# A change to a kernel

A Trainium2 kernel in raw Bass. Each change is traced through the code before it is run; then its result is given, and at the end why.

## The inputs

The reference program's inputs, by name, type and shape:

~~~text
x: float32 [6250, 256]
src: int32 [100000]
dst: int32 [100000]
L0_gnn_W1: float32 [256, 512]
L0_gnn_b1: float32 [512]
L0_gnn_W2: float32 [512, 256]
L0_gnn_b2: float32 [256]
L0_ffn_Wr: float32 [256, 8]
L0_ffn_br: float32 [8]
L0_ffn_W1: float32 [8, 256, 256]
L0_ffn_b1: float32 [8, 256]
L0_ffn_g1: float32 [8, 256]
L0_ffn_be1: float32 [8, 256]
L0_ffn_m1: float32 [8, 256]
L0_ffn_v1: float32 [8, 256]
L0_ffn_W2: float32 [8, 256, 256]
L0_ffn_b2: float32 [8, 256]
L0_ffn_g2: float32 [8, 256]
L0_ffn_be2: float32 [8, 256]
L0_ffn_m2: float32 [8, 256]
L0_ffn_v2: float32 [8, 256]
L0_ffn_Wo: float32 [8, 256, 256]
L0_ffn_bo: float32 [8, 256]
~~~

## The kernel

This version passes the check below. Parts that the changes do not touch are left out, as marked.

~~~python
import itertools
from contextlib import ExitStack
import concourse.bass as bass
from concourse import mybir
F32 = mybir.dt.float32
F16 = mybir.dt.float16
I32 = mybir.dt.int32
ALU = mybir.AluOpType
ACT = mybir.ActivationFunctionType
AX = mybir.AxisListType
ENG = mybir.EngineType
P = 128
N = 6250
D = 256
KD = D // P
HID = 512
KH = HID // P
E_EDGES = 100000
EX = 8
BINS = -(-N // P)
LAST = N - (BINS - 1) * P
NPAD = BINS * P
EP, EF = 125, 800
EDGE_ROWS = [(0, 112), (112, 13)]
SW = 1024
NBLK = SW // P
# ... lines 27 to 32 left out
NENT = BOUND
# ... lines 34 to 95 left out
WS = 64.0
BN_NAMES = ["b1", "g1", "be1", "m1", "v1", "b2", "g2", "be2", "m2", "v2"]
def build(nc, x, src, dst, gW1, gb1, gW2, gb2, Wr, br, bn, W1, W2, Wo, bo, out):
    xn_dram = nc.dram_tensor("xn_hilo", (NPAD, 2 * D), F16, kind="Internal").ap()
    x_dram = nc.dram_tensor("x_whole_bins", (NPAD, D), F32, kind="Internal").ap()
    with ExitStack() as ctx:
        def sb(name, shape, dt):
            return ctx.enter_context(nc.sbuf_tensor(name, shape, dt))
        def ps(name, shape, dt=F32):
            return ctx.enter_context(nc.psum_tensor(name, shape, dt))
        def sem(name):
            return ctx.enter_context(nc.semaphore(name))
        acc = sb("acc", [P, BINS, D], F32)
# ... lines 109 to 119 left out
        W12 = sb("W12", [P, KD, D], F32)
# ... lines 121 to 124 left out
        bns = sb("bns", [P, 2, 2 * EX], F32)
        bnt = sb("bnt", [P, 2, 2 * EX], F32)
        ident = sb("ident", [P, P], F32)
# ... lines 128 to 133 left out
        h1 = sb("h1", [P, 2, 2, KD, GT * P], F16)
        h2 = sb("h2", [P, 2, 2, KD, GT * P], F16)
# ... lines 136 to 148 left out
        wh = sb("wh", [P, GT, EX], F16)
        w3 = sb("w3", [P, GT, 3 * EX], F32)
        wT = sb("wT", [3 * EX, GT * P], F16)
        lowrow = sb("lowrow", [3 * EX, 2], F32)
        bolow = sb("bolow", [3 * EX, D], F32)
# ... lines 154 to 159 stand in the diff
        xrs = sb("xrs", [P, BINS], F32)
        epsln = sb("epsln", [P, 1], F32)
        epsbn = sb("epsbn", [P, 1], F32)
        ones = sb("ones", [P, P], F32)
        negd = sb("negd", [P, P], F32)
        cmat = sb("cmat", [P, P], F32)
        nid = sb("nid", [P, P], F16)
        wid = sb("wid", [P, P], F32)
# ... lines 168 to 170 left out
        pcoli = sb("pcoli", [P, NBLK], I32)
        pcol = sb("pcol", [P, NBLK], F32)
        iri = sb("iri", [P, P], I32)
        bcol = sb("bcol", [P, 1], F32)
        prm = sb("prm", [2 * EX, 10, P], F32)
# ... lines 176 to 184 left out
        b1c = sb("b1c", [P, KH], F32)
        wst = h2[:].rearrange("p q a k n -> p (q a k n)").bitcast(F32).rearrange(
            "p (s k n) -> p s k n", s=4, k=KD)
# ... lines 188 to 197 left out
        Mm = gb32[:, 2 * NENT:3 * NENT]
        bk = hT[:].rearrange("p k n -> p (k n)")[:, 0:NENT]
        prw = gb32[0:2 * EX, 4 * NENT:4 * NENT + 8 * P].rearrange("p (l q n) -> p l q n", l=2, q=4)
        yt32 = yT[:].rearrange("p q a k n -> p (q a k n)").bitcast(F32)
# ... lines 202 to 208 stand in the diff
        xt32 = xt[:].rearrange("p a t d -> p (a t d)")
        nsx = xt32.bitcast(F16).rearrange("p (s d) -> p s d", s=8)
        gw1 = xt32[:, 0:KD * HID].rearrange("p (k n) -> p k n", k=KD)
# ... lines 212 to 217 stand in the diff
        PT = ps("PT", [P, 2, 512])
        PN = ps("PN", [P, 2, D])
        PL = ps("PL", [P, 2, D])
        SHARED = (PN, PL, PT[:, 1, :].rearrange("p (a d) -> p a d", a=2))
        PQ = PT[:, 0, :]
# ... lines 223 to 229 stand in the diff
            "oh_ready", "select", "own", "nmr_ready", "max_ready", "bo_split", "ent_done", "acc_done",
            "xt_in0", "xt_in1", "xb_ready", "x2_ready", "sd_ready", "y_ready",
# ... lines 232 to 238 stand in the diff
        place_of = {u: i for i, u in enumerate(users)}
        third = {}
        for st in range(EX * G):
            for h in range(halves_of(st)):
# ... lines 243 to 246 left out
            return third[x, halves_of(x) - 1]
        def product(n):
            return PT[:, n % 2, :].rearrange("p (a d) -> p a d", a=2)
        def xT(n):
# ... lines 251 to 265 stand in the diff
            return SHARED[place_of[user] % len(SHARED)]
        turn_at = []
        block = ctx.enter_context(nc.Block())
        NW = 3 * EX + 1
# ... lines 270 to 276 left out
        def _(sp):
            for r, n in EDGE_ROWS:
                sp.dma_start(edges[r:r + n, 0, :], src.rearrange("(p n) -> p n", p=EP)[r:r + n, :]).then_inc(
                    s["edges_in"], 16)
                sp.dma_start(edges[r:r + n, 1, :], dst.rearrange("(p n) -> p n", p=EP)[r:r + n, :]).then_inc(
                    s["edges_in"], 16)
            sp.wait_ge(s["mem0"], 1)
            for c in range(4):
                sp.dma_start(acc[:, 12 * c:12 * c + 12, :], x[12 * c * P:(12 * c + 12) * P, :].rearrange(
                    "(t p) d -> p t d", p=P)).then_inc(s["x_in"], 16)
            sp.dma_start(acc[0:LAST, BINS - 1, :], x[(BINS - 1) * P:N, :]).then_inc(s["x_in"], 16)
            sp.dma_start(gw1, gW1.rearrange("(k p) n -> p k n", p=P)).then_inc(s["gnnw_in"], 16)
            sp.dma_start(gw2, gW2.rearrange("(k p) n -> p k n", p=P)).then_inc(s["gnnw_in"], 16)
            for j, a in enumerate(bn):
                sp.dma_start(prm[:, j, :], a.rearrange("e (k p) -> (e k) p", p=P)).then_inc(s["small_in"], 16)
            for i in range(3):
                sp.dma_start(bosb[i * EX:(i + 1) * EX, :], bo).then_inc(s["small_in"], 16)
            sp.dma_start(br1[:], br.rearrange("(a n) -> a n", a=1)).then_inc(s["small_in"], 16)
            sp.dma_start(b2r[:], gb2.rearrange("(a n) -> a n", a=1)).then_inc(s["small_in"], 16)
            with nc.allow_non_contiguous_dma(reason="512 biases, once"):
                sp.dma_start(b1c[:], gb1.rearrange("(c p) -> p c", p=P)).then_inc(s["small_in"], 16)
            sp.wait_ge(s["x_in"], 16 * 5)
            for c in range(4):
                sp.dma_start(x_dram[12 * c * P:(12 * c + 12) * P, :].rearrange("(t p) d -> p t d", p=P),
                             acc[:, 12 * c:12 * c + 12, :]).then_inc(s["x_stored"], 16)
            sp.dma_start(x_dram[(BINS - 1) * P:NPAD, :], acc[:, BINS - 1, :]).then_inc(s["x_stored"], 16)
# ... lines 303 to 315 stand in the diff
                sp.wait_ge(s["xnhi_ready"], n + 1)
                sp.wait_ge(s["xnlo_ready"], n + 1)
                sp.dma_start(xn_dram[2 * n * P:(2 * n + w) * P, :].rearrange("(t p) d -> p t d", p=P),
                             nsx[:, 2 * (n % 4):2 * (n % 4) + w, :]).then_inc(s[f"nst_stored{n % 4}"], 16)
            load_weights(range(4, W_EARLY))
            sp.wait_ge(s["x_stored"], 16 * 5)
            sp.wait_ge(s["ord_ready"], 1)
            sp.wait_ge(s["prep_pe"], 3)
            for i in range(4):
                sp.wait_ge(s[f"nst_stored{i}"], 16 * ((TWOS - 1 - i) // 4 + 1))
            def load_x(g):
# ... lines 327 to 329 left out
                for i in range(GS[g]):
                    sp.dma_start(xt[:, g % 2, i, :], x_dram[bass.ds(b[i] * P, P), :]).then_inc(s[f"xt_in{g % 2}"], 16)
            def store(g):
                _, b = nc.values_load_multi_w_load_instructions(
                    ordi[0:1, FIRST[g]:FIRST[g + 1]], engines=[ENG.SP], min_val=0, max_val=BINS - 1,
                    skip_runtime_bounds_check_because=IN_RANGE)
                sp.wait_ge(s["y3_added"], all_thirds(EX * g + EX - 1))
# ... lines 337 to 344 stand in the diff
                    sp.wait_ge(s[f"out{g % 2}"], loads_upto(g))
                    load_x(g + 2)
            for g in (G - 2, G - 1):
                sp.wait_ge(s[f"out{g % 2}"], loads_upto(g))
        @block.gpsimd
        def _(pool):
# ... lines 351 to 354 left out
            pool.memset(acc[:, BINS - 1, :], 0.0).then_inc(s["mem0"], 1)
            step(pool.memset(ident[:], 0.0))
            step(pool.iota(pidx[:], pattern=[[0, 1]], base=0, channel_multiplier=1))
            step(pool.iota(iri[:], pattern=[[1, P]], base=0, channel_multiplier=0))
            step(pool.iota(pcoli[:], pattern=[[1, NBLK]], base=0, channel_multiplier=NBLK))
            step(pool.memset(ones[:], 1.0))
            step(pool.memset(epsln[:], EPS_LN))
            step(pool.memset(epsbn[:], EPS_BN))
# ... lines 363 to 381 left out
            def bias(ins):
# ... lines 383 to 394 left out
            for i in range(4):
                pool.wait_ge(s[f"nst_stored{i}"], 16 * ((TWOS - 1 - i) // 4 + 1))
# ... lines 397 to 405 left out
        def _(act):
            act.wait_ge(s["edges_in"], 32 * len(EDGE_ROWS))
            nc.scalar.activation(srcf[0:EP, :], edges[0:EP, 0, :], ACT.Copy).then_inc(s["srcf_ready"], 1)
            act.wait_ge(s["srcf_ready"], 1)
            act.wait_ge(s["consts"], 20)
            counted = iter(range(BINS + 1))
            def count(n):
                for b in itertools.islice(counted, n):
                    if b:
                        act.wait_ge(s["counted"], b)
                    nc.scalar.activation(junk[0:EP, :], srcf[0:EP, :], ACT.Sign, bias=cntb[0:EP, b:b + 1],
                                         accum_out=cnt[0:EP, b:b + 1]).then_inc(s["counted"], 1)
# ... lines 418 to 432 stand in the diff
                for i, t in enumerate(twos(n)):
                    nc.scalar.activation(acc[:, t, :], product(n)[:, i, :], ACT.Copy,
                                         scale=xrs[:, t:t + 1]).then_inc(s["acc_set"], 1)
                if n >= 4:
                    act.wait_ge(s[f"nst_stored{n % 4}"], 16 * (n // 4))
                act.wait_ge(s["acc_set"], twos(n)[-1] + 1)
                w = len(twos(n))
                nc.scalar.activation(nsx[:, 2 * (n % 4):2 * (n % 4) + w, 0:D], acc[:, 2 * n:2 * n + w, :],
                                     ACT.Copy).then_inc(s["xnhi_ready"], 1)
            def projected_low(n):
                act.wait_ge(s["xnd_done"], n + 1)
                w = len(twos(n))
                nc.scalar.activation(nsx[:, 2 * (n % 4):2 * (n % 4) + w, D:2 * D], PN[:, 0:w, :],
# ... lines 446 to 495 stand in the diff
                if late is not None:
                    weight_low(late)
                late = n if by_pe(n) else None
            if late is not None:
                weight_low(late)
            def deviation(g):
                act.wait_ge(s["var_ready"], g + 1)
                nc.scalar.activation(sd[:, 0:GS[g]], mv[:, 0:GS[g], 1], ACT.Sqrt, bias=epsln[:]).then_inc(s["sd_ready"], 1)
            def normalise(g):
                act.wait_ge(s["nmr_ready"], g + 1)
                if g:
                    act.wait_ge(s["yT_done"], halves_upto(g, -1))
                for i in range(GS[g]):
                    nc.scalar.activation(hs[:, i, :], xt[:, g % 2, i, :], ACT.Identity, bias=nmr[:, i:i + 1],
                                         scale=rstd[:, i:i + 1]).then_inc(s["y_ready"], 1)
            def y_high(g, half):
                w = len(bins_of(g, half)) * P
                act.wait_ge(s["yT_done"], halves_upto(g, half))
                nc.scalar.activation(yT[:, g % 2, 0, :, 2 * half * P:2 * half * P + w], PQk[:, :, 0:w],
                                     ACT.Copy).then_inc(s["yhi_ready"], 1)
            def exps(g):
                act.wait_ge(s["max_ready"], g + 1)
                for i in range(GS[g]):
                    nc.scalar.activation(ew[:, i, :], lg[:, i, :], ACT.Exp, bias=nmx[:, i:i + 1],
                                         accum_out=es[:, i:i + 1]).then_inc(s["ex_ready"], 1)
            def weights_T(g):
                act.wait_ge(s["wT_done"], g + 1)
                nc.scalar.activation(wT[:, 0:GS[g] * P], PQ[0:3 * EX, 0:GS[g] * P], ACT.Copy).then_inc(s["wT_sb"], 1)
            def z1(x, h):
# ... lines 525 to 528 left out
                sc, sh = bns[:, 0, 2 * e + h:2 * e + h + 1], bnt[:, 0, 2 * e + h:2 * e + h + 1]
                nc.scalar.activation(h1[:, e % 2, 0, h, 0:w], PA[:, h, 0:w], ACT.Relu, bias=sh, scale=sc)
                nc.scalar.activation(PA[:, h, 0:w], PA[:, h, 0:w], ACT.Relu, bias=sh,
                                     scale=sc).then_inc(s["z1_ready"], 1)
            def z2(x, h):
                e, w = x % EX, GS[x // EX] * P
                act.wait_ge(s["l2_done"], 2 * x + h + 1)
                if x >= 2:
                    act.wait_ge(s["l3_done"], all_thirds(x - 2))
                sc, sh = bns[:, 1, 2 * e + h:2 * e + h + 1], bnt[:, 1, 2 * e + h:2 * e + h + 1]
                nc.scalar.activation(h2[:, e % 2, 0, h, 0:w], PB[:, h, 0:w], ACT.Relu, bias=sh, scale=sc)
                nc.scalar.activation(PB[:, h, 0:w], PB[:, h, 0:w], ACT.Relu, bias=sh,
                                     scale=sc).then_inc(s["z2_ready"], 1)
            deviation(0)
            normalise(0)
            for half in range(nhalf(0)):
                y_high(0, half)
            exps(0)
            for h in range(2):
                z1(0, h)
            for x in range(EX * G):
# ... lines 550 to 556 left out
                if after and e == 5:
                    deviation(g + 1)
# ... lines 559 to 571 left out
        def _(dve):
# ... lines 573 to 575 left out
            def partition_signs():
# ... lines 577 to 586 left out
                V.tensor_scalar(sgn[:], gray[:, 2:10], -2.0, 1.0, ALU.mult, ALU.add).then_inc(s["diag"], 1)
                dve.wait_ge(s["diag"], 11)
                dve.wait_ge(s["consts"], 11)
                for j in range(7):
                    V.tensor_scalar(dsg[:, j, :], ident[:], sgn[:, 1 + j:2 + j], None, ALU.mult).then_inc(s["diag"], 1)
# ... lines 592 to 600 left out
            def batch_norm():
# ... lines 602 to 607 left out
                dve.wait_ge(s["bn_sqrt"], 2)
# ... lines 609 to 615 left out
                for l in range(2):
                    V.tensor_tensor(prw[:, l, 3, :], prw[:, l, 3, :], prm[:, 5 * l + 2, :], ALU.add).then_inc(s["prep_dve"], 1)
# ... lines 618 to 636 left out
            def schedule():
# ... lines 638 to 643 left out
                dve.wait_ge(s["sched_pe"], 1)
# ... lines 645 to 658 left out
                dve.wait_ge(s["sched_pe"], 2)
                st(V.tensor_scalar(Lm[:], PL[0:BINS, 0, 0:BINS], sm[:, 5:6], None, ALU.is_gt))
                yield
                dve.wait_ge(s["sched_pe"], 3)
# ... lines 663 to 673 left out
                dve.wait_ge(s["sched_pe"], 4)
# ... lines 675 to 683 left out
                dve.wait_ge(s["sched_pe"], 5)
# ... lines 685 to 700 left out
            for level in range(1, 11):
                m = 1 << level
                width = -(-EF // m) * m
                if level == 10:
                    V.tensor_scalar(keyf[1 - cur[0]], keyf[cur[0]], sgn[:, 0:1], None, ALU.mult).then_inc(s["sorted_step"], 1)
# ... lines 706 to 717 left out
            for j in range(1, 8):
                for hf in range(2):
                    dve.wait_ge(s["turned"], 4 * (j - 1) + hf + 1)
                    part = slice(hf * 512, hf * 512 + 512)
# ... lines 722 to 732 left out
                for d in range(j - 1, 0, -1):
# ... lines 734 to 738 left out
                    if j == 6 and d == 2:
                        next(pieces)
                if j in (5, 7):
                    next(pieces)
                o = keyf[1 - cur[0]]
                dve.wait_ge(s["turned"], 4 * (j - 1) + 3)
# ... lines 745 to 747 left out
                dve.wait_ge(s["turned"], 4 * (j - 1) + 4)
                compare(khalf[:], PB[:, 1, :], o[:, 0:512], o[:, 512:SW])
                cur[0] = 1 - cur[0]
                for d in range(9, 0 if j < 7 else TILE_LOG, -1):
                    if d == 1:
                        last_step(keyf[cur[0]], keyf[1 - cur[0]], 2)
# ... lines 754 to 762 stand in the diff
                    next(pieces)
            turn_at.append(cnt_[0])
            assert cur[0] == SORTED_IN
# ... lines 766 to 773 left out
            dve.wait_ge(s["sched_pe"], 6)
            V.tensor_copy(pat[:, 0:SLOTS], PL[:, 1, 0:SLOTS]).then_inc(s["firsts"], 1)
# ... lines 776 to 779 left out
            first_columns = slice(0, SLOTS)
# ... lines 781 to 785 left out
            V.scalar_tensor_tensor(out=srel[:, first_columns], in0=bk[:, first_columns], scalar=-float(P),
                                   in1=srcs[:, first_columns], op0=ALU.mult, op1=ALU.add).then_inc(s["firsts"], 1)
            for blk in range(2, NBLK):
                dve.wait_ge(s["sched_pe"], 6 + blk - 1)
# ... lines 790 to 797 left out
            dve.wait_ge(s["sched_pe"], 6 + NBLK)
            for i in range(2):
                V.tensor_copy(pat[:, SLOTS + i * RE:SLOTS + (i + 1) * RE], PT[:, i, 0:RE]).then_inc(s["select"], 1)
            dve.wait_ge(s["select"], NBLK + 2)
            V.tensor_scalar(dsti[:, SLOTS:], pati[:, SLOTS:], MASK, None, ALU.bitwise_and).then_inc(s["select"], 1)
            dve.wait_ge(s["select"], NBLK + 3)
            V.tensor_scalar(dsti[:, SLOTS:], dsti[:, SLOTS:], N - 1, None, ALU.min).then_inc(s["ord_ready"], 1)
            def other_rows():
                V.tensor_scalar(srcs[:, SLOTS:].bitcast(I32), pati[:, SLOTS:], BITS, MASK, ALU.logical_shift_right,
                                ALU.bitwise_and).then_inc(s["select"], 1)
                dve.wait_ge(s["select"], NBLK + 4)
                V.tensor_copy(srcs[:, SLOTS:], srcs[:, SLOTS:].bitcast(I32)).then_inc(s["select"], 1)
                dve.wait_ge(s["select"], NBLK + 5)
                V.scalar_tensor_tensor(out=srel[:, SLOTS:], in0=bk[:, SLOTS:], scalar=-float(P), in1=srcs[:, SLOTS:],
                                       op0=ALU.mult, op1=ALU.add).then_inc(s["select"], 1)
                dve.wait_ge(s["select"], NBLK + 6)
# ... lines 814 to 831 left out
            count = [0]
            own_at = {}
            def own(ins, wait=True):
                ins.then_inc(s["own"], 1)
                count[0] = count[0] + 1
                if wait:
                    dve.wait_ge(s["own"], count[0])
# ... lines 839 to 844 left out
            def rows_add(g, half):
# ... lines 846 to 851 left out
                for i in range(n):
                    to = xt[:, g % 2, 2 * half + i, :]
                    ins = V.tensor_tensor(to, to, accf[:, bass.ds(b[i] * D, D)], ALU.add)
                ins.then_inc(s["x2_ready"], 1)
            def statistics(g, half):
# ... lines 857 to 864 left out
                ins.then_inc(s["var_ready"], 1)
            def shift(g):
# ... lines 867 to 869 left out
                V.scalar_tensor_tensor(out=nmr[:, 0:T], in0=mv[:, 0:T, 0], scalar=-1.0, in1=rstd[:, 0:T],
                                       op0=ALU.mult, op1=ALU.mult).then_inc(s["nmr_ready"], 1)
            def y_low(g, half):
# ... lines 873 to 877 left out
            def maxima(g):
# ... lines 879 to 884 left out
                V.tensor_scalar(nmx[:, 0:T], mx[:, 0:T], -1.0, None, ALU.mult).then_inc(s["max_ready"], 1)
# ... lines 886 to 917 left out
            def weigh(x, half):
# ... lines 919 to 929 left out
                for i in range(2 * half, min(2 * half + 2, T)):
                    ins = V.scalar_tensor_tensor(out=xt[:, par, i, :], in0=bank(("L", x, half))[:, i % 2, :],
                                                 scalar=w64[:, par, i, e:e + 1],
                                                 in1=xt[:, par, i, :], op0=ALU.mult, op1=ALU.add)
                ins.then_inc(s["y3_added"], 1)
# ... lines 935 to 941 stand in the diff
            dve.wait_ge(s["xnhi_ready"], TWOS)
            for p in range(PRO_PAIRS):
                add_pair(p, p >= 4)
# ... lines 945 to 948 left out
                if p < len(by_dve):
                    weight_low(by_dve[p])
                if p == PRO_AT["bias"]:
                    for half in range(nhalf(0)):
                        x_and_bias(0, half)
                if p == PRO_AT["rows"]:
# ... lines 955 to 957 left out
                if p == PRO_AT["shift"]:
                    shift(0)
                if p == PRO_AT["y_low"]:
# ... lines 961 to 966 left out
            for x in range(EX * G):
# ... lines 968 to 1000 left out
                if two and e == 6:
                    y_low(g + 1, 1)
# ... lines 1003 to 1017 left out
                weigh(EX * G - 1, half)
        @block.tensor
        def _(pe):
# ... lines 1021 to 1032 stand in the diff
                for i, t in enumerate(twos(n)):
# ... lines 1034 to 1040 stand in the diff
                for k in range(KD):
                    for c in range(KH):
                        last = T_.transpose(PT[:, c // 2, (c % 2) * D + k * P:(c % 2) * D + k * P + P],
                                            gw1[:, k, c * P:(c + 1) * P], ident[:])
                last.then_inc(s["prep_pe"], 1)
                pe.wait_ge(s["prep_act"], KH + 1)
                for m in range(KD):
                    for c in range(KH):
                        T_.matmul(PN[:, m, :], w1T[:, c, m * P:(m + 1) * P], gw2[:, c, :], start=c == 0, stop=c == KH - 1)
                pe.wait_ge(s["small_in"], 16 * 16)
                pe.wait_ge(s["nmean_ready"], 1)
                for c in range(KH):
                    T_.matmul(PL[:, 0, :], b1b[:, c, :], gw2[:, c, :], start=c == 0, stop=False)
                T_.matmul(PL[:, 0, :], ones[0:1, :], b2r[:], start=False, stop=True)
                T_.matmul(PL[:, 1, 0:EX], ones[0:1, :], br1[:], start=True, stop=True).then_inc(s["prep_pe"], 1)
            def centre():
                pe.wait_ge(s["prep_act"], KH + 2)
                for m in range(KD):
                    for k in range(KD):
                        last = T_.matmul(PN[:, m, :], (cmat if k == m else negd)[:], W12[:, k, :], start=k == 0,
# ... lines 1061 to 1067 stand in the diff
                        last = T_.transpose(PL[:, 1, (2 * l + q) * 16:(2 * l + q) * 16 + 16], prw[:, l, 2 + q, :],
                                            ident[0:2 * EX, 0:2 * EX])
                last.then_inc(s["prep_pe"], 1)
            upto = [0]
# ... lines 1072 to 1074 left out
            def warm(bank, gap=WARM_GAP):
# ... lines 1076 to 1079 left out
                for _ in range(WARM_N):
                    T_.matmul(bank[:, 0:P], ident[:], ones[:], start=True, stop=True)
            def project(n):
                if n >= 2:
                    pe.wait_ge(s["acc_set"], twos(n - 2)[-1] + 1)
                for i in range(len(twos(n))):
                    for k in range(KD):
                        last = T_.matmul(product(n)[:, i, :], xT(n)[:, k, i * P:(i + 1) * P], W12[:, k, :], start=k == 0,
                                         stop=k == KD - 1)
                last.then_inc(s["proj_done"], 1)
            def rows_rest(pairs):
                for n in pairs:
                    if n + 1 < TWOS:
                        project(n + 1)
# ... lines 1094 to 1096 left out
                    w = len(twos(n))
                    T_.matmul(PN[:, 0:w, :], ident[:], acc[:, 2 * n:2 * n + w, :], start=True, stop=False)
                    T_.matmul(PN[:, 0:w, :], nid[:], nsx[:, 2 * (n % 4):2 * (n % 4) + w, 0:D], start=False,
                              stop=True).then_inc(s["xnd_done"], 1)
            def weights_rest(pieces):
                for n in pieces:
                    _, width, hi, _ = piece(n)
# ... lines 1104 to 1125 stand in the diff
                    for b in range(4 * hf, 4 * hf + 4):
                        last = T_.matmul(pa[:, b * P:(b + 1) * P], keyf[cur][:, b * P:(b + 1) * P], dsg[:, j - 1, :],
# ... lines 1128 to 1136 stand in the diff
                              stop=True).then_inc(s["sched_pe"], 1)
                rows_rest(XN_AT.get((j, "A"), ()))
                if j == 6:
                    pe.wait_ge(s["sched_dve"], SCHED_M)
                    pe.wait_ge(s["sorted_step"], upto[0] + 6)
                    for i in range(2):
                        T_.matmul(PB[:, i, 0:HE], bbc[:], Mm[0:BINS, i * HE:(i + 1) * HE], start=True, stop=True)
                        last = T_.matmul(PA[:, i, 0:HE], dbc[:], Mm[0:BINS, i * HE:(i + 1) * HE], start=True, stop=True)
                    last.then_inc(s["sched_pe"], 1)
                if j == 7:
# ... lines 1147 to 1157 stand in the diff
                    for b in range(4 * hf, 4 * hf + 4):
                        last = T_.transpose(pb[:, b * P:(b + 1) * P], keyf[cur][:, b * P:(b + 1) * P], ident[:])
# ... lines 1160 to 1165 stand in the diff
                    T_.matmul(PL[0:BINS, 0, 0:1], cnt[:, 0:BINS], ones[:, 0:1], start=True, stop=True)
                    T_.matmul(PL[0:BINS, 0, 1:2], cnt[:, 1:BINS + 1], ones[:, 0:1], start=True,
                              stop=True).then_inc(s["sched_pe"], 1)
                if j == 5:
# ... lines 1170 to 1176 stand in the diff
            for i, blk in enumerate([*range(0, NBLK, 2), *range(1, NBLK, 2)]):
                if i % (NBLK // 2) == 0:
                    pe.wait_ge(s["sorted_step"], n - 1 if i == 0 else n)
# ... lines 1180 to 1186 stand in the diff
                    last = T_.matmul(PT[:, i, 0:RE], keyf[SORTED_IN][:, blk * P:(blk + 1) * P],
                                     Pm[blk % 2][:, i * RE:(i + 1) * RE], start=blk == 0, stop=blk == NBLK - 1)
                last.then_inc(s["sched_pe"], 1)
            def evicted(user):
# ... lines 1191 to 1198 left out
            def entries(p):
                to = bank(("E", p))
                if p == 2:
                    pe.wait_ge(s["select"], NBLK + 2)
# ... lines 1203 to 1211 left out
            def y_T(g, half):
# ... lines 1213 to 1258 left out
            def L2(x, h):
# ... lines 1260 to 1267 left out
                for k in range(KD):
                    for wp, yp in PASSES:
                        last = T_.matmul(PB[:, h, 0:w], wsp[1][:, e, k, wp, h * P:(h + 1) * P],
# ... lines 1271 to 1273 left out
            def L3(x, half):
# ... lines 1275 to 1281 left out
                for i in range(2 * half, min(2 * half + 2, GS[g])):
                    n = 0
                    for k in range(KD):
                        for wp, yp in PASSES:
                            last = T_.matmul(to[:, i % 2, :], h2[:, e % 2, yp, k, i * P:(i + 1) * P],
# ... lines 1287 to 1293 stand in the diff
                if p == PRO_AT["y_T"]:
                    y_T(0, 0)
            assert len(in_pairs) <= PRO_PAIRS
            pe.wait_ge(s["wlo_ready"], place_by_pe(NW - 1))
            pe.wait_ge(s["wlo_dve"], place_by_dve(NW - 1))
# ... lines 1299 to 1301 left out
            for x in range(EX * G):
# ... lines 1303 to 1333 left out
                if after and e == 5:
                    y_T(g + 1, 0)
# ... lines 1336 to 1338 left out
                L3(EX * G - 1, half)
IN_RANGE = ("a bin is a sum of at most BINS - 1 ones of the schedule's masks, or the place of the one in a row "
            "of a permutation matrix, whatever the edges are")
# ... lines 1342 to 1356 stand in the diff
    for level, turn, n in table:
# ... lines 1358 to 1367 stand in the diff
LOCAL_CUR = 56 % 2
TILE_LOG = 7
SORTED_IN = (56 + 28 + 70 - TILE_LOG) % 2
# ... lines 1371 to 1388 left out
~~~

## The check

Each version is built for the chip and then run in the instruction-level simulator with its race detector on. The run must end, and the outputs must be finite and agree with the reference within bounds. A version can fail by a data race, a semaphore race, a deadlock, NaN or inf, wrong values, a read of memory that it has not written, or a refusal by the build. The simulator fills memory that was never written with NaN and refuses most reads of bytes that still belong to an earlier tile. The race detector takes semaphore waits and drains, with what follows from them, as order. Queue order serves between TensorE's matmuls and transposes, except in the row-tile case below; on another engine it does not order a compute instruction's write after an earlier compute instruction's read, whatever the distance. It also counts as data races, when nothing orders them, two engines on one PSUM bank and 32-partition quadrant, reads included; two matmuls from different row tiles of one tiling mode into one bank and quadrant; and two Pool instructions in which different Q7 cores both read or both write the same 16 partitions, the cores being counted from each operand's start partition. A wait on an engine's compute instruction covers its earlier compute instructions. Most reads of SBUF or PSUM bytes last written under another tensor's name are refused, padding included.

## Change 1, to the kernel above

~~~diff
--- before.py
+++ after.py
@@ -154,6 +154,8 @@
         junk = sb("junk", [P, EF], F16)
         cntb = sb("cntb", [P, BINS + 1], F32)
         cnt = sb("cnt", [P, BINS + 1], F32)
+        sums = sb("sums", [P, BINS], F32)
+        junk2 = sb("junk2", [P, 2, D], F16)
         nmean = sb("nmean", [P, BINS], F32)
         sqs = sb("sqs", [P, BINS], F32)
         xsd = sb("xsd", [P, BINS], F32)
@@ -202,7 +204,6 @@
         pat = yt32[:, 0:NENT]
         srcf = yt32[:, 0:EF]
         srcs = yt32[:, 1024:1024 + NENT]
-        x2junk = junk[:, 0:D]
         h132 = h1[:].rearrange("p a b k n -> p (a b k n)").bitcast(F32)
         Pm = [h132[:, i * NENT:i * NENT + 2 * RE] for i in range(2)]
         PmA = junk[:].bitcast(F32)[:, 0:NBLK * SLOTS]
@@ -212,6 +213,7 @@
         gw2 = xt32[:, 1024:1024 + KH * D].rearrange("p (k n) -> p k n", k=KH)
         w1T = hT[:].rearrange("p k n -> p (k n)").rearrange("p (c n) -> p c n", c=KH)
         b1b = yt32[:, 1024:1024 + KH * P].rearrange("p (c n) -> p c n", c=KH)
+        wst1 = h132.rearrange("p (s k n) -> p s k n", s=4, k=KD)
         wsp32 = [w[:].rearrange("p e k h d -> p (e k h d)").bitcast(F32) for w in wsp]
         PA = ps("PA", [P, 2, 512])
         PB = ps("PB", [P, 2, 512])
@@ -223,7 +225,7 @@
         PQk = PQ.rearrange("p (k n) -> p k n", k=KD)
         s = {n: sem(n) for n in (
             "edges_in", "x_in", "gnnw_in", "small_in", "consts", "keys", "sorted_step", "turned", "diag",
-            "srcf_ready", "counted", "xT_done", "xT_sb", "x_summed", "nmean_ready", "x_squared", "var_ready", "xsd_ready",
+            "srcf_ready", "counted", "xT_done", "xT_sb", "x_summed", "sum_done", "nmean_ready", "x_squared", "var_ready", "xsd_ready",
             "xrs_ready", "x_stored", "proj_done", "acc_set", "xnhi_ready", "xnd_done", "wd_done", "xnlo_ready", "wlo_dve", "nst_stored0", "nst_stored1",
             "nst_stored2", "nst_stored3", "whi_ready", "wlo_ready",
             "prep_pe", "prep_dve", "prep_act", "firsts", "first_ready", "prep_own", "bn_sqrt", "sched_dve", "sched_pe", "b12_ready",
@@ -232,7 +234,7 @@
             "yT_done", "yhi_ready", "ylo_ready", "lg_done", "ex_ready", "w_ready", "wT_done", "wT_sb",
             "bo_done", "bo_added", "l1_done", "l2_done", "l3_done", "z1_ready", "z2_ready", "lo1_ready", "lo2_ready",
             "y3_added", "out0", "out1", "ord_ready", "mem0")}
-        wst_in = [sem(f"wst_in{i}") for i in range(4)]
+        wst_in = [sem(f"wst_in{i}") for i in range(8)]
         gat = [sem(f"gathered{i}") for i in range(SLOTS)]
         plan = entry_plan()
         users = bank_users(plan)
@@ -251,15 +253,20 @@
             if n < 3 * EX:
                 return wsp32[n // EX][:, n % EX * 512:n % EX * 512 + 512].rearrange("p (k r) -> p k r", k=KD)
             return yt32[:, 1536:1536 + KD * P].rearrange("p (k r) -> p k r", k=KD)
+        def stage(n):
+            return (wst1 if n % 8 >= 4 else wst)[:, n % 4, :, :]
+        def turned(n):
+            bank_ = PT[:, n % 2, :] if n < XHALF else PL[:].rearrange("p a d -> p (a d)")
+            return bank_.rearrange("p (k r) -> p k r", k=KD)
         def by_pe(n):
-            return n < W_FIRST or (n - W_FIRST) % 2 == 1
+            return n % 2 == 1
         def place_by_pe(n):
             return sum(by_pe(i) for i in range(n + 1))
         def place_by_dve(n):
             return n + 1 - place_by_pe(n)
         def rest(n):
             i = place_by_pe(n) - 1
-            return (PT if n < W_FIRST else PA)[:, i % 2, :].rearrange("p (a d) -> p a d", a=2)
+            return PA[:, i % 2, :].rearrange("p (a d) -> p a d", a=2)
         def twos(n):
             return range(2 * n, min(2 * n + 2, BINS))
         def bank(user):
@@ -303,13 +310,15 @@
             def load_weights(pieces):
                 for n in pieces:
                     w, width, _, _ = piece(n)
-                    if n >= 4:
-                        sp.wait_ge(s["whi_ready"], n - 3)
-                        if by_pe(n - 4):
-                            sp.wait_ge(s["wlo_ready"], place_by_pe(n - 4))
+                    if 4 <= n < 8:
+                        sp.wait_ge(s["sched_pe"], 6 + NBLK)
+                    if n >= 8:
+                        sp.wait_ge(s["whi_ready"], n - 7)
+                        if by_pe(n - 8):
+                            sp.wait_ge(s["wlo_ready"], place_by_pe(n - 8))
                         else:
-                            sp.wait_ge(s["wlo_dve"], place_by_dve(n - 4))
-                    sp.dma_start(wst[:, n % 4, :, 0:width], w).then_inc(wst_in[n % 4], 16)
+                            sp.wait_ge(s["wlo_dve"], place_by_dve(n - 8))
+                    sp.dma_start(stage(n)[:, :, 0:width], w).then_inc(wst_in[n % 8], 16)
             load_weights(range(4))
             for n in range(TWOS):
                 w = len(twos(n))
@@ -337,8 +346,8 @@
                 for i in range(GS[g]):
                     sp.dma_start(out[bass.ds(b[i] * P, P), :], xt[:, g % 2, i, :]).then_inc(s[f"out{g % 2}"], 16)
             load_x(0)
+            load_weights(range(W_EARLY, NW))
             load_x(1)
-            load_weights(range(W_EARLY, NW))
             for g in range(G):
                 store(g)
                 if g + 2 < G:
@@ -418,15 +427,14 @@
             def x_transposed(n):
                 act.wait_ge(s["xT_done"], n + 1)
                 r = len(twos(n)) * P
-                nc.scalar.activation(xT(n), PT[:, n % 2, :].rearrange("p (k r) -> p k r", k=KD)[:, :, 0:r],
-                                     ACT.Copy).then_inc(s["xT_sb"], 1)
+                nc.scalar.activation(xT(n), turned(n)[:, :, 0:r], ACT.Copy).then_inc(s["xT_sb"], 1)
             def prep(ins):
                 ins.then_inc(s["prep_act"], 1)
             def squares(bins):
                 for t in bins:
                     if t:
                         act.wait_ge(s["x_squared"], t)
-                    nc.scalar.activation(x2junk, acc[:, t, :], ACT.Square, bias=nmean[:, t:t + 1],
+                    nc.scalar.activation(junk2[:, 1, :], acc[:, t, :], ACT.Square, bias=nmean[:, t:t + 1],
                                          accum_out=sqs[:, t:t + 1]).then_inc(s["x_squared"], 1)
             def projected(n):
                 act.wait_ge(s["proj_done"], n + 1)
@@ -446,50 +454,80 @@
                                      ACT.Copy).then_inc(s["xnlo_ready"], 1)
             def weight_high(n):
                 _, width, hi, _ = piece(n)
-                act.wait_ge(wst_in[n % 4], 16 * (n // 4 + 1))
-                nc.scalar.activation(hi, wst[:, n % 4, :, 0:width], ACT.Copy, scale=WS).then_inc(s["whi_ready"], 1)
+                act.wait_ge(wst_in[n % 8], 16 * (n // 8 + 1))
+                nc.scalar.activation(hi, stage(n)[:, :, 0:width], ACT.Copy, scale=WS).then_inc(s["whi_ready"], 1)
             def weight_low(n):
                 _, width, _, lo = piece(n)
                 act.wait_ge(s["wd_done"], place_by_pe(n))
                 nc.scalar.activation(lo, rest(n)[:, :, 0:width], ACT.Copy).then_inc(s["wlo_ready"], 1)
-            count(COUNTS[0])
+            def summed(n):
+                for t in twos(n):
+                    if t > 2 * XHALF:
+                        act.wait_ge(s["sum_done"], t - 2 * XHALF)
+                    nc.scalar.activation(junk2[:, 0, :], acc[:, t, :], ACT.Copy,
+                                         accum_out=sums[:, t:t + 1]).then_inc(s["sum_done"], 1)
+            count(16)
+            for n in range(XHALF):
+                x_transposed(n)
+                count(1 if n % 3 == 2 else 2)
+            act.wait_ge(s["x_summed"], 1)
+            nc.scalar.activation(nmean[:, 0:2 * XHALF], PL[:, 0, 0:2 * XHALF], ACT.Copy).then_inc(s["nmean_ready"], 1)
             act.wait_ge(s["small_in"], 16 * 16)
-            for l in range(2):
-                nc.scalar.activation(prw[:, l, 0, :], prm[:, 5 * l + 4, :], ACT.Sqrt,
-                                     bias=epsbn[0:2 * EX, :]).then_inc(s["bn_sqrt"], 1)
             for c in range(KH):
                 prep(nc.scalar.activation(b1b[:, c, :], ones[:], ACT.Copy, scale=b1c[:, c:c + 1]))
-            for n in range(TWOS):
-                x_transposed(n)
-                count(n % 2 * COUNTS[1])
-            act.wait_ge(s["x_summed"], 1)
-            nc.scalar.activation(nmean[:], PL[:, 0, 0:BINS], ACT.Copy).then_inc(s["nmean_ready"], 1)
             act.wait_ge(s["prep_pe"], 1)
             prep(nc.scalar.activation(w1T.rearrange("p c n -> p (c n)"), PT[:].rearrange("p a n -> p (a n)"), ACT.Copy))
             act.wait_ge(s["nmean_ready"], 1)
-            squares(range(20))
+            squares(range(16))
             act.wait_ge(s["prep_pe"], 2)
             prep(nc.scalar.activation(W12[:], PN[:], ACT.Copy))
             prep(nc.scalar.activation(brb[:], PL[:, 1, 0:EX], ACT.Copy))
             nc.scalar.activation(b12[:], PL[:, 0, :], ACT.Copy).then_inc(s["b12_ready"], 1)
-            squares(range(20, BINS))
-            act.wait_ge(s["x_squared"], BINS)
-            nc.scalar.activation(xsd[:], sqs[:], ACT.Sqrt, bias=epsln[:], scale=1.0 / D).then_inc(s["xsd_ready"], 1)
-            act.wait_ge(s["prep_pe"], 3)
-            prep(nc.scalar.activation(W12[:], PN[:], ACT.Copy))
-            act.wait_ge(s["prep_pe"], 4)
+            squares(range(16, 2 * XHALF))
+            act.wait_ge(s["x_squared"], 2 * XHALF)
+            nc.scalar.activation(xsd[:, 0:2 * XHALF], sqs[:, 0:2 * XHALF], ACT.Sqrt, bias=epsln[:],
+                                 scale=1.0 / D).then_inc(s["xsd_ready"], 1)
             for l in range(2):
-                prep(nc.scalar.activation(bns[:, l, :], PL[:, 1, 32 * l:32 * l + 16], ACT.Copy))
-                prep(nc.scalar.activation(bnt[:, l, :], PL[:, 1, 32 * l + 16:32 * l + 32], ACT.Copy))
+                nc.scalar.activation(prw[:, l, 0, :], prm[:, 5 * l + 4, :], ACT.Sqrt,
+                                     bias=epsbn[0:2 * EX, :]).then_inc(s["bn_sqrt"], 1)
+            count(4)
+            for n in range(XHALF, TWOS):
+                x_transposed(n)
+                summed(n)
+                if n == XHALF + 3:
+                    act.wait_ge(s["prep_pe"], 3)
+                    prep(nc.scalar.activation(W12[:], PN[:], ACT.Copy))
+                if n == 19:
+                    count(6)
+                if n == 20:
+                    count(4)
+            assert next(counted, None) is None
+            act.wait_ge(s["sum_done"], BINS - 2 * XHALF)
+            nc.scalar.activation(nmean[:, 2 * XHALF:], sums[:, 2 * XHALF:], ACT.Copy,
+                                 scale=-1.0 / D).then_inc(s["nmean_ready"], 1)
+            act.wait_ge(s["nmean_ready"], 2)
             act.wait_ge(s["x_stored"], 16 * 5)
             act.wait_ge(s["xrs_ready"], 1)
+            rest_squares = iter(range(2 * XHALF, BINS))
             for n in range(TWOS):
+                if n == XHALF:
+                    act.wait_ge(s["xrs_ready"], 2)
                 projected(n)
                 if n:
                     projected_low(n - 1)
-                count(COUNTS[2])
+                if n == 1:
+                    act.wait_ge(s["prep_pe"], 4)
+                    for l in range(2):
+                        prep(nc.scalar.activation(bns[:, l, :], PL[:, 1, 32 * l:32 * l + 16], ACT.Copy))
+                        prep(nc.scalar.activation(bnt[:, l, :], PL[:, 1, 32 * l + 16:32 * l + 32], ACT.Copy))
+                if n < 9:
+                    squares(itertools.islice(rest_squares, 3))
+                if n == 8:
+                    act.wait_ge(s["x_squared"], BINS)
+                    nc.scalar.activation(xsd[:, 2 * XHALF:], sqs[:, 2 * XHALF:], ACT.Sqrt, bias=epsln[:],
+                                         scale=1.0 / D).then_inc(s["xsd_ready"], 1)
             projected_low(TWOS - 1)
-            assert next(counted, None) is None
+            assert next(rest_squares, None) is None
             late = None
             for n in range(NW):
                 weight_high(n)
@@ -754,9 +792,10 @@
                     else:
                         halves(keyf[cur[0]], keyf[1 - cur[0]], SW, 1 << d, False)
                     cur[0] = 1 - cur[0]
-                    if j == 2 and d == XRS_AT:
-                        dve.wait_ge(s["xsd_ready"], 1)
-                        V.reciprocal(xrs[:], xsd[:]).then_inc(s["xrs_ready"], 1)
+                    if XRS_AT.get(j) == d:
+                        part = slice(0, 2 * XHALF) if j == 2 else slice(2 * XHALF, BINS)
+                        dve.wait_ge(s["xsd_ready"], j // 2)
+                        V.reciprocal(xrs[:, part], xsd[:, part]).then_inc(s["xrs_ready"], 1)
                 if j == 1:
                     batch_norm()
                 if 4 <= j < 6:
@@ -935,7 +974,7 @@
             def weight_low(n):
                 _, width, hi, lo = piece(n)
                 dve.wait_ge(s["whi_ready"], n + 1)
-                V.scalar_tensor_tensor(out=lo, in0=wst[:, n % 4, :, 0:width], scalar=WS, in1=hi, op0=ALU.mult,
+                V.scalar_tensor_tensor(out=lo, in0=stage(n)[:, :, 0:width], scalar=WS, in1=hi, op0=ALU.mult,
                                        op1=ALU.subtract).then_inc(s["wlo_dve"], 1)
             by_dve = [n for n in range(NW) if not by_pe(n)]
             dve.wait_ge(s["b12_ready"], 1)
@@ -1021,12 +1060,14 @@
             T_ = nc.tensor
             pa, pb = [x_[:].rearrange("p a n -> p (a n)") for x_ in (PA, PB)]
             def x_turned(n):
-                if n >= 2:
-                    pe.wait_ge(s["xT_sb"], n - 1)
+                if n == XHALF:
+                    pe.wait_ge(s["prep_act"], KH + 3)
+                    pe.wait_ge(s["b12_ready"], 1)
+                elif n >= 2:
+                    pe.wait_ge(s["xT_sb"], n - 1 if n < XHALF else n)
                 for i, t in enumerate(twos(n)):
                     for k in range(KD):
-                        last = T_.transpose(PT[:, n % 2, k * D + i * P:k * D + i * P + P], acc[:, t, k * P:(k + 1) * P],
-                                            ident[:])
+                        last = T_.transpose(turned(n)[:, k, i * P:i * P + P], acc[:, t, k * P:(k + 1) * P], ident[:])
                 last.then_inc(s["xT_done"], 1)
             def x_means(n):
                 pe.wait_ge(s["xT_sb"], n + 1)
@@ -1034,7 +1075,7 @@
                     for k in range(KD):
                         last = T_.matmul(PL[:, 0, t:t + 1], xT(n)[:, k, i * P:(i + 1) * P], negd[:, 0:1], start=k == 0,
                                          stop=k == KD - 1)
-                if n == TWOS - 1:
+                if n == XHALF - 1:
                     last.then_inc(s["x_summed"], 1)
             def prep():
                 pe.wait_ge(s["gnnw_in"], 32)
@@ -1061,7 +1102,7 @@
                                          stop=k == KD - 1)
                 last.then_inc(s["prep_pe"], 1)
             def bn_turned():
-                pe.wait_ge(s["b12_ready"], 1)
+                pe.wait_ge(s["xT_sb"], TWOS)
                 pe.wait_ge(s["prep_dve"], 2)
                 for l in range(2):
                     for q in range(2):
@@ -1104,22 +1145,22 @@
                     pe.wait_ge(s["whi_ready"], n + 1)
                     if place_by_pe(n) > 2:
                         pe.wait_ge(s["wlo_ready"], place_by_pe(n) - 2)
-                    T_.matmul(rest(n)[:, :, 0:width], wid[:], wst[:, n % 4, :, 0:width], start=True, stop=False)
+                    T_.matmul(rest(n)[:, :, 0:width], wid[:], stage(n)[:, :, 0:width], start=True, stop=False)
                     T_.matmul(rest(n)[:, :, 0:width], nid[:], hi, start=False, stop=True).then_inc(s["wd_done"], 1)
             pe.wait_ge(s["consts"], 22)
             pe.wait_ge(s["x_in"], 16 * 5)
             x_turned(0)
-            for n in range(TWOS):
-                if n + 1 < TWOS:
+            for n in range(XHALF):
+                if n + 1 < XHALF:
                     x_turned(n + 1)
                 x_means(n)
-            pe.wait_ge(s["xT_sb"], TWOS)
+            pe.wait_ge(s["xT_sb"], XHALF)
             prep()
             pe.wait_ge(s["diag"], 18)
             turn = iter(turn_at)
             cur = LOCAL_CUR
             for j in range(1, 8):
-                if (j - 1, "B") not in XN_AT:
+                if j == 1:
                     warm(pa)
                 for hf in range(2):
                     pe.wait_ge(s["sorted_step"], at(next(turn)))
@@ -1128,9 +1169,9 @@
                                          start=True, stop=True)
                     last.then_inc(s["turned"], 1)
                 if j == 2:
+                    x_turned(20)
+                if j == 3:
                     bn_turned()
-                    pe.wait_ge(s["prep_act"], KH + 4)
-                    project(0)
                 if j == 5:
                     pe.wait_ge(s["sched_dve"], SCHED_B)
                     T_.matmul(PL[0:BINS, 0, 0:BINS], mb[:], ident[0:BINS, 0:BINS], start=True,
@@ -1147,11 +1188,10 @@
                     pe.wait_ge(s["sched_dve"], SCHED_T)
                     T_.matmul(PL[:, 0, 0:BINS], bbc[:], Rm[:], start=True, stop=True).then_inc(s["sched_pe"], 1)
                 rows_rest(XN_AT.get((j, "S"), ()))
-                weights_rest(W_AT.get((j, "A"), ()))
                 cur = (cur + j) % 2
                 if j == 6:
                     pe.wait_ge(s["sched_dve"], SCHED_T - 1)
-                if (j, "A") not in XN_AT:
+                if j == 1 or (j, "A") not in XN_AT and j > 2:
                     warm(pb)
                 for hf in range(2):
                     pe.wait_ge(s["sorted_step"], at(next(turn)))
@@ -1160,6 +1200,13 @@
                     last.then_inc(s["turned"], 1)
                 if j == 1:
                     centre()
+                    for n in range(XHALF, 20):
+                        x_turned(n)
+                if j == 2:
+                    for n in range(21, TWOS):
+                        x_turned(n)
+                    pe.wait_ge(s["prep_act"], KH + 4)
+                    project(0)
                 if j == 4:
                     pe.wait_ge(s["prep_act"], KH + 8)
                     pe.wait_ge(s["counted"], BINS + 1)
@@ -1170,7 +1217,6 @@
                     pe.wait_ge(s["sched_dve"], SCHED_B + 1)
                     T_.matmul(PL[0:BINS, 1, 0:2], Lm[:], sm[:, 3:5], start=True, stop=True).then_inc(s["sched_pe"], 1)
                 rows_rest(XN_AT.get((j, "B"), ()))
-                weights_rest(W_AT.get((j, "B"), ()))
             pe.wait_ge(s["firsts"], 1)
             warm(pb, 6)
             n = next(turn)
@@ -1180,7 +1226,6 @@
                 last = T_.matmul(PL[:, 1, 0:SLOTS], keyf[SORTED_IN][:, blk * P:(blk + 1) * P],
                                  PmA[:, blk * SLOTS:(blk + 1) * SLOTS], start=i == 0, stop=i == NBLK - 1)
             last.then_inc(s["sched_pe"], 1)
-            pe.wait_ge(s["wlo_ready"], W_FIRST)
             for blk in range(NBLK):
                 pe.wait_ge(s["select"], blk + 1)
                 for i in range(2):
@@ -1287,7 +1332,7 @@
                                              wsp[2][:, e, k, wp, :], start=n == 0, stop=n == 5)
                             n += 1
                 last.then_inc(s["l3_done"], 1)
-            in_pairs = [n for n in range(W_FIRST, NW) if by_pe(n)]
+            in_pairs = [n for n in range(NW) if by_pe(n)]
             for p in range(PRO_PAIRS):
                 entries(p)
                 weights_rest(in_pairs[p:p + 1])
@@ -1342,15 +1387,14 @@
 PRO_PAIRS = 13
 DUE = 5
 BIAS_AT = 3
-XRS_AT = 8
-COUNTS = (28, 1, 1)
-PRO_AT = {"bias": 5, "rows": 8, "shift": 9, "y_T": 10, "y_low": 11}
+XRS_AT = {2: 8, 4: 6}
+PRO_AT = {"bias": 8, "rows": 8, "shift": 9, "y_T": 10, "y_low": 11}
 PLACES = {0: (), 1: (2,), 2: (0, 3), 3: (0, 2, 4), 4: (0, 1, 2, 4), 5: (0, 1, 2, 3, 4)}
 SCHED_B = 11
 SCHED_M = SCHED_B + 9
 SCHED_T = SCHED_M + 5
-W_FIRST = 6
 W_EARLY = 16
+XHALF = 12
 TWOS = (BINS + 1) // 2
 def shares(table):
     at, first = {}, 0
@@ -1358,10 +1402,9 @@
         at[level, turn] = range(first, first + n)
         first += n
     return at, first
-W_AT, w_all = shares([(7, "A", 5), (7, "B", 1)])
-XN_AT, xn_all = shares([(2, "B", 3), (3, "A", 1), (3, "B", 4), (4, "A", 1), (4, "B", 4), (5, "A", 2), (5, "B", 3),
-                        (6, "A", 1), (6, "S", 3), (6, "B", 3)])
-assert w_all == W_FIRST and xn_all == TWOS
+XN_AT, xn_all = shares([(3, "A", 1), (3, "B", 4), (4, "A", 1), (4, "B", 4), (5, "A", 2), (5, "B", 3),
+                        (6, "A", 1), (6, "S", 2), (6, "B", 4), (7, "A", 3)])
+assert xn_all == TWOS
 WARM_GAP = 10
 WARM_N = 10
 PASSES = [(0, 0), (0, 1), (1, 0)]
~~~

### Trace

1. The diff, in order.
- New SBUF `sums` (196 B per partition) and `junk2` (1024 B); `x2junk` goes.
- `wst1` views `h132` as four more weight stages.
- Semaphore `sum_done` is new; `wst_in` grows from 4 to 8.
- `stage(n)` and `turned(n)` are new; `by_pe` becomes odd n; `rest` uses only PA.
- SP: `load_weights` gets an 8-deep ring; pieces 16 to 24 move before `load_x(1)`.
- ACT: transposes, means, squares, counts and square roots are split at `XHALF` = 12.
- DVE: the reciprocal is done in two parts.
- PE: transposes 12 to 24 go into the sort, through PL; `bn_turned` moves to j = 3; early `weights_rest` calls and the `wlo_ready, W_FIRST` wait go; `in_pairs` covers all odd n.
- Constants: `XRS_AT`, `PRO_AT["bias"]` 5 to 8, `XN_AT`; `W_FIRST` and `W_AT` go.

2. Counts. BINS = 49, so 50 counts are needed. `count(16)`; twelve trips give four ones and eight twos, 20 more; then 4, 6 and 4: 16+20+4+6+4 = 50. The assert holds. `XN_AT` sums to 1+4+1+4+2+3+1+2+4+3 = 25 = TWOS.

3. Does PL as a single transpose buffer collide with its readers? x_turned(12) waits `prep_act` KH+3 = 7 (b1b 4, w1T 5, W12 6, brb 7) and `b12_ready` 1, so the ACT reads of PL are done. x_turned(13) waits `xT_sb` 13, the copy of pair 12; x_turned(24) waits 24. `bn_turned` waits `xT_sb` 25. This closes.

4. Are the means and squares ordered? `summed` writes `junk2[:, 0, :]`: bin 24 without a wait, bin 25 after `sum_done` 1, bin 48 after 24. `nmean[:, 24:]` is written after `sum_done` 25, and `nmean_ready` 2 is waited before the later squares. Squares use `junk2[:, 1, :]`, each after the one before. Trips n = 0 to 8 take 3 each, 25 bins done by n = 8. projected(8) overwrites only bins 16 and 17, and projected(12) comes after `x_squared` 49. No unread x is overwritten.

5. Could DVE's second reciprocal deadlock? At j = 4, d = 6 it waits `xsd_ready` 2, which ACT gives after projected(8) and projected_low(7). These need project(8) and the PN matmuls of pair 7. Pairs 6 to 9 are at (4,"B"), which PE reaches after its second j = 4 turn, already consumed by DVE before its local steps. ACT waits `xrs_ready` 2 only at n = 12. No cycle here.

6. The removed wait `pe.wait_ge(s["wlo_ready"], W_FIRST)` stood before the PT selection matmuls. PT's last ACT reader is projected(24), whose `xnhi_ready` increment is needed by the pair-24 PN matmul that reads `nsx`. The wait for it is in a part left out, so this is not fully closed by printed lines.

7. Is `wst1` free when loaded? Pieces 4 to 7 wait `sched_pe` 6+NBLK = 14, after the last PE read of `Pm`. Piece 8 waits `whi_ready` 1 and `wlo_dve` 1; piece 15 waits `whi_ready` 8 and `wlo_ready` 4. `stage(n)` and `wst_in[n % 8]` agree with `16 * (n // 8 + 1)`. The ring itself is consistent.

8. Now the weight work in the prologue, PE side. `in_pairs = [n for n in range(NW) if by_pe(n)]`, NW = 25, gives 1, 3, ..., 23: 12 entries. `weights_rest(in_pairs[p:p+1])` does one per trip: p = 0 piece 1, p = 5 piece 11, p = 10 piece 21, p = 11 piece 23. Before the change the list was 7, 9, ..., 23, nine entries, done at p = 8. The assert `len(in_pairs) <= PRO_PAIRS` holds, 12 against 13. But the same loop has `if p == PRO_AT["y_T"]: y_T(0, 0)` with `"y_T": 10`, directly after `weights_rest`. Does the y_T of p = 10 depend on piece 23 of p = 11?

9. ACT side, in order: `for n in range(NW): weight_high(n)`, then `weight_low(late)`. At n = 23, late becomes 23. At n = 24, weight_high(24) runs and then weight_low(23), which has `act.wait_ge(s["wd_done"], place_by_pe(n))`; place_by_pe(23) = 12. Only `weights_rest` increments `wd_done`, once per piece. After p = 10 it stands at 11.

10. What does y_T(0, 0) need? It is the transpose of group 0's normalised rows; ACT's `y_high` waits for its `yT_done`. The rows are in `hs`, written by `normalise(0)` with `y_ready`. The body of `y_T` is left out, but its input is `hs` and `y_ready` is the signal that fills it. The first `deviation(0)` and `normalise(0)` calls come after the whole weight loop on ACT, so after weight_low(23).

11. The chain: PE at p = 10 waits for `y_ready`; ACT has to pass `wd_done` 12 first; the twelfth increment is PE's matmul at p = 11, behind the waiting y_T in PE's queue. The Trainium skill's PSUM page says matmuls start and complete in program order, and only LDWEIGHTS may be pulled ahead, so piece 23 cannot overtake.

12. Can another part release it? DVE's `shift(0)` at p = 9 feeds `nmr_ready`, but normalise sits behind ACT's wait whatever DVE does. DVE needs ACT's `sd_ready` for the variance, behind the same wait, so it stops too. SP's loads do not matter: load 24 needs only `whi_ready` 17 and `wlo_dve` 9, met at DVE's p = 8. No other instruction increments `wd_done`. The cycle stands on every schedule.

13. Would an earlier place fail? `PRO_AT["bias"]` = 8: `load_x(0)` follows piece 15, which needs piece 7, done at p = 3, so bias gets its data. PN's reuse by the entries follows the gathers, which follow `nst_stored` and so `xnlo_ready`. No earlier race is shown by the printed lines.

14. Weighing: the first halves of the change hold together. Moving all odd weight pieces into the prologue makes twelve trips of PE weight work, while y_T stays at trip 10 and ACT finishes every weight before its first normalise. PE waits for ACT and ACT for PE's later instruction. The forecast is a deadlock in the prologue.

Verdict before the run: it deadlocks (chance of passing: 3 in 100).

### Result

The version deadlocked.

~~~text
DeadlockException: Deadlock detected!
simulate(): machine quiescent with 23 timeline(s) still parked — deadlock:
  core 0 I-1357: parked on SemWait { wait: SyncWait { sync_type: semaphore, id: 150, ant_name: Some("ent_done"), wait_mode: sem_ge_imm, wait_value: Some(12), wait_reg: None }, receive_overhead_ns: 8 }
  core 0 I-19433: parked on SemWait { wait: SyncWait { sync_type: semaphore, id: 157, ant_name: Some("y_ready"), wait_mode: sem_ge_imm, wait_value: Some(1), wait_reg: None }, receive_overhead_ns: 29 }
  core 0 I-29924: parked on SemWait { wait: SyncWait { sync_type: semaphore, id: 175, ant_name: Some("y3_added"), wait_mode: sem_ge_imm, wait_value: Some(8), wait_reg: None }, receive_overhead_ns: 0 }
  core 0 I-4722: parked on SemWait { wait: SyncWait { sync_type: semaphore, id: 125, ant_name: Some("wd_done"), wait_mode: sem_ge_imm, wait_value: Some(12), wait_reg: None }, receive_overhead_ns: 8 }
[cut]
~~~

## Trying a fix

Steps 8 to 11 found this fault. `y_ready` 1 is PE's wait in `y_T(0, 0)` at p = 10; `wd_done` 12 is ACT's wait in `weight_low(23)`. The repair must issue piece 23 before `y_T`; trip 10 is reached already. The message is cut.

~~~diff
--- before.py
+++ after.py
@@ -1336,5 +1336,8 @@
             for p in range(PRO_PAIRS):
                 entries(p)
-                weights_rest(in_pairs[p:p + 1])
+                if p < PRO_AT["y_T"]:
+                    weights_rest(in_pairs[p:p + 1])
+                elif p == PRO_AT["y_T"]:
+                    weights_rest(in_pairs[p:])
                 if p == PRO_AT["y_T"]:
                     y_T(0, 0)
~~~

Trip 10 now issues pieces 21 and 23, so `wd_done` reaches 12 before `y_T`. Piece 23 needs `whi_ready` 24 and `wlo_ready` 10; its load needs at most `wlo_dve` 8, given by DVE's trip 7, before `shift(0)`. Each odd piece is still issued once. Neither bank order nor the count after the loop changes. The risk left is a later fault in the reuse of `h1` or in left-out lines that the deadlock hid. Chance of passing: 82 in 100.

The patched version passed the check.

The run confirms that piece 23 ahead of `y_T(0, 0)` ends the deadlock; on a chip it was not run. It cures the fault and keeps all the odd pieces in the prologue. It gives up piece 23 in trip 11: `y_T` now stands behind two pieces. "The repair must issue piece 23 before `y_T`" is too strong: the code requires only that ACT's rows not wait for a piece behind `y_T`. Places 11 and 12 for `y_T` and `y_low` would also put piece 23 first and leave it in trip 11; untested. That "trip 10 is reached already" rests on reading the unnamed `y_ready` waiter as PE.

## Why change 1 failed

An engine must not wait for a signal that another engine gives only after work queued behind that wait. The rule comes from the two program orders, PE's and ACT's, which no schedule can change.

In the earlier kernel the same ACT order stood, but PE's last weight piece fell two trips before `y_T`.

A chip would hang too: the Trainium skill's hang page names unsatisfiable semaphore waits as a cause of hangs. Not run there.

The trace in hindsight. The forecast was right, and steps 8 to 11 decided it.

Step 4, "Trips n = 0 to 8 take 3 each", is false: 25 bins make eight trips of 3 and one bin at n = 8. Step 12, "DVE needs ACT's `sd_ready` for the variance", is false: DVE signals `var_ready` itself and `deviation` takes the root of that.

Step 10 infers the `y_ready` wait from a left-out body; the message bears it out. Step 12's claim that DVE stops rests on the left-out body of `shift`; the engine of the `ent_done` 12 waiter is not printed. Step 6's doubt about PT concerns lines that stay in the patched version, which the simulator accepted.

To carry over. When work is moved into a software-pipelined prologue, recount the trip in which each engine's last piece falls, and check that no engine waits in an earlier trip for something the other issues only after that last piece.
